# A change to a kernel

A Trainium2 kernel in raw Bass. Each change is traced through the code before it is run; then its result is given, and at the end why.

## The inputs

From the reference program:

~~~python
kernel_name = 'mk_recurrent_d2_jaxref_r8_f5a789'
~~~

The reference program's inputs, by name, type and shape:

~~~text
L0_attn_hidden_states: float32 [8, 1024, 128]
L0_attn_in_proj_w: float32 [512, 128]
L0_attn_conv_w: float32 [256, 4]
L0_attn_conv_b: float32 [256]
L0_attn_x_proj_w: float32 [96, 256]
L0_attn_dt_proj_w: float32 [256, 64]
L0_attn_dt_proj_b: float32 [256]
L0_attn_A_log: float32 [256, 16]
L0_attn_D: float32 [256]
L0_attn_out_proj_w: float32 [128, 256]
L0_ffn_expert_sel: float32 [16, 128]
L0_ffn_keys: float32 [16, 128, 32]
L0_ffn_values: float32 [16, 32, 128]
L0_ffn_route_scale: float32 [1]
L1_attn_W_left: float32 [256, 128]
L1_attn_conv_w: float32 [256, 1, 4]
L1_attn_conv_b: float32 [256]
L1_attn_W_delta: float32 [256, 256]
L1_attn_b_delta: float32 [256]
L1_attn_W_B: float32 [16, 256]
L1_attn_W_C: float32 [16, 256]
L1_attn_A_log: float32 [16]
L1_attn_W_right: float32 [256, 128]
L1_attn_ln_g: float32 [256]
L1_attn_ln_b: float32 [256]
L1_attn_W_out: float32 [128, 256]
L1_ffn_gate_w: float32 [8, 128]
L1_ffn_gate_b: float32 [8]
L1_ffn_expert_bias: float32 [8]
L1_ffn_w1: float32 [8, 128, 512]
L1_ffn_b1: float32 [8, 512]
L1_ffn_w2: float32 [8, 512, 128]
L1_ffn_b2: float32 [8, 128]
~~~

## The kernel

This version passes the check below. Parts that the changes do not touch are left out, as marked.

~~~python
from contextlib import ExitStack
import concourse.bass as bass
from concourse import mybir
ALU = mybir.AluOpType
ACT = mybir.ActivationFunctionType
AX = mybir.AxisListType
F32 = mybir.dt.float32
I32 = mybir.dt.int32
BF16 = mybir.dt.bfloat16
EXP_LN = "natural_log_exp_and_others"
P = 128
SEQS, LEN, DM = 8, 1024, 128
CH = 2
HALF = LEN // 2
TILES = LEN // P
NS = 16
UNITS = 2 * NS
TAPS = 4
RANK = 64
E0, K0, EH = 16, 4, 32
E1, FF = 8, 512
FB = FF // P
BLOCKS = LEN // P + E1 - 1
LAG = 2
AHEAD = 3
# ... lines 26 to 30 left out
def at_least(eng, sem, value):
    if isinstance(value, int) and value <= 0:
        return
    eng.wait_ge(sem, value)
def build(nc, T, out):
    ctx = ExitStack()
    with ctx:
        def sb(name, shape, dt=F32):
            return ctx.enter_context(nc.sbuf_tensor(name, shape, dt))
        def pb(name, n=512):
            return ctx.enter_context(nc.psum_tensor(name, [P, n], F32))
        def sem(name):
            return ctx.enter_context(nc.semaphore(name))
        x1_dram = T["x1"]
        ident = sb("ident", [P, P])
        part_rows = sb("part_rows", [96, 2 * NS])
        spread = sb("spread", [96, 2 * NS, P], BF16)
        in_w = sb("in_w", [P, 4 * P])
        conv_w = [sb(f"conv_w{l}", [P, CH, TAPS]) for l in range(2)]
        conv_b = [sb(f"conv_b{l}", [P, CH]) for l in range(2)]
        x_w = sb("x_w", [P, CH, RANK + 2 * NS])
        dt_w = sb("dt_w", [RANK, CH * P])
# ... lines 53 to 58 stand in the diff
        values = sb("values", [P, 4, DM])
        route = sb("route", [P, 1])
        delta_w = sb("delta_w", [P, CH, CH * P])
        side_w = sb("side_w", [P, 4 * P])
# ... lines 63 to 69 stand in the diff
        expert_bias = sb("expert_bias", [P, E1])
        before = sb("before", [P, P], BF16)
        ones = sb("ones", [P, P], BF16)
        tile_sizes = sb("tile_sizes", [P, E1, E1])
        tile_numbers = sb("tile_numbers", [P, BLOCKS, E1])
        idle = sb("idle", [P, 2])
        small = sb("small", [P, 4, 2 * NS])
        x_tok = sb("x_tok", [P, TILES, DM])
        x_back = sb("x_back", [P, TILES, DM])
        sum_tok = sb("sum_tok", [P, TILES, DM])
        g_tok = [sb(f"g_tok{q}", [P, TILES, DM]) for q in range(2)]
        stats = sb("stats", [P, TILES, 6])
        mv = sb("mv", [P, TILES, 2])
        rstd = sb("rstd", [P, TILES])
# ... lines 84 to 90 stand in the diff
        proj_rows = sb("proj_rows", [RANK + 2 * NS, LEN])
        parts = [sb(f"parts{q}", [96, LEN], BF16) for q in range(2)]
        rest = u[0:2 * NS, 0, :]
        mid = sb("mid", [2 * NS, LEN], BF16)
# ... lines 95 to 100 left out
        expert = [sb(f"expert{j}", [P, 2 * FF + FB + DM]) for j in range(2)]
# ... lines 102 to 107 left out
        block_y = [sb(f"block_y{j}", [P, DM]) for j in range(2)]
# ... lines 109 to 119 left out
        block_expert = [sb(f"block_expert{j}", [P, BLOCKS], I32) for j in range(2)]
        decay = [sb(f"decay{j}", [P, LEN]) for j in range(4)]
        hs = [sb(f"hs{j}", [P, LEN]) for j in range(2)]
        c_sb = [sb(f"c_sb{j}", [P, LEN]) for j in range(4)]
        weighted = [sb(f"weighted{j}", [P, LEN]) for j in range(4)]
        c_dram = [nc.dram_tensor(f"c_rows{q}", (NS, LEN), F32, kind="Internal").ap() for q in range(2)]
        sp_a = [x_tok[:, :, :].rearrange("p a b -> p (a b)"), xn[:, :, :].rearrange("p a b -> p (a b)")]
        sp_e = [conv_in[:, 0, TAPS:TAPS + LEN], sum_tok[:, :, :].rearrange("p a b -> p (a b)")]
        sp_t = conv_in[:, 1, TAPS:TAPS + LEN]
        one_col = hs[0][:, 0:CH * P].rearrange("p (c d) -> p c d", c=CH)
# ... lines 130 to 136 stand in the diff
        loaded = sem("loaded")
        prep = sem("prep")
        prep_act = sem("prep_act")
# ... lines 140 to 143 left out
        block_out = [sem(f"block_out{j}") for j in range(2)]
# ... lines 145 to 152 left out
        decay_ready = sem("decay_ready")
        inject_ready = sem("inject_ready")
        scanned = sem("scanned")
# ... lines 156 to 162 stand in the diff
        turned_stats = sem("turned_stats")
        ln_step = sem("ln_step")
        rstd_ready = sem("rstd_ready")
# ... lines 166 to 173 left out
        shifted, low_ready, log_ready, dt_ready = sem("shifted"), sem("low_ready"), sem("log_ready"), sem("dt_ready")
        u_ready, u_rest = sem("u_ready"), sem("u_rest")
        back_step1, back_done = sem("back_step1"), sem("back_done")
# ... lines 177 to 194 stand in the diff
            BLOCK += [(2 * i, f"T{i}", 0), (2 * i + 1, f"H{i}", 0), (2 * i + 2, f"Y{i}", 1)]
        def layer_at(seq):
            return None if seq < 0 or seq >= 2 * SEQS else int(seq >= SEQS)
        def uses(like):
            b, f = layer_at(like - 1), layer_at(like + 1)
            U = [(k, 0, n, j) for k, n, j in (BLOCK if layer_at(like) == 1 else [])] \
                + [(k, 1, n, j) for k, n, j in (BACK[b] if b is not None else [])] \
                + [(k, 2, n, j) for k, n, j in (FRONT[f] if f is not None else [])]
            return [(n, j) for k, _, n, j in sorted(U, key=lambda v: (v[0], v[1]))]
        BANKS = {like: [[n for n, b in uses(like) if b == j] for j in range(2)] for like in range(-1, 2 * SEQS + 1)}
# ... lines 205 to 210 left out
        def fill(pe, B, name):
            j, count = use(B, name)
            at_least(pe, free[j], count - 1)
            return side_ps[j], full[j]
        def taken(eng, B, name):
            j, count = use(B, name)
            eng.wait_ge(free[j], count)
        def take(eng, B, name):
            j, count = use(B, name)
            eng.wait_ge(full[j], count)
            return side_ps[j], free[j]
        def wait_apart(dve, sem, value):
            dve.wait_ge(sem, value)
            dve.tensor_copy(idle[:, 1:2], idle[:, 0:1])
# ... lines 225 to 251 left out
        def block_count(s, i):
            return PER_BODY[i % 2] * s + i // 2 + 1
# ... lines 254 to 261 left out
        def sp_blocks(sp, B, s, par, k):
            i = k // 2
            if k % 2 == 0 and 1 <= i <= BLOCKS:
                taken(sp, B, f"Y{i - 1}")
                sp.dma_start(T[f"sorted_y{par}"][(i - 1) * P:i * P, :], block_y[(i - 1) % 2][:, :])\
                    .then_inc(block_out[(i - 1) % 2], 16)
            if k % 2 == 0 and i + 1 < BLOCKS:
                sp_load_block(sp, B, s, par, i + 1)
        def pe_blocks(pe, B, s, k):
            i = k // 2
            if k % 2 == 0:
                if 1 <= i <= BLOCKS:
                    n = i - 1
                    taken(pe, B, f"H{n}")
# ... lines 276 to 283 stand in the diff
                    pe.transpose(bank[:, 0:P], block_x[i % 2][:, :], ident[:, :]).then_inc(done, 1)
            elif i < BLOCKS:
                pe.wait_ge(expert_in[i % 2], 16 * block_count(s, i))
                taken(pe, B, f"T{i}")
                bank, done = fill(pe, B, f"H{i}")
                for m in range(FB):
                    mm = pe.matmul(bank[:, m * P:(m + 1) * P], expert[i % 2][:, m * P:(m + 1) * P], block_xT[i % 2][:, :],
                                   start=True, stop=True)
# ... lines 292 to 317 stand in the diff
                s = front
                pool.wait_ge(experts_ready, s + 1)
                pool.wait_ge(zeroed, 16 * 2 * (BLOCKS - 1))
                for j in range(2):
                    at_least(pool, block_in[j], 16 * PER_BODY[j] * (s - 1))
            if back is not None and k == B_GATHER:
                for j in range(2):
                    pool.wait_ge(block_out[j], 16 * PER_BODY[j] * (back + 1))
        def pool_indirect(pool, front, back, par, k):
            if front is not None and S_SCATTER <= k < S_SCATTER + TILES // 2:
# ... lines 328 to 331 left out
            if back is not None and B_GATHER <= k < B_GATHER + TILES // 2:
                for n in range(2):
                    j = 2 * (k - B_GATHER) + n
                    pool.indirect_dma_start(g_tok[par][:, j, :], None, T[f"sorted_y{par}"],
                                            bass.IndirectOffsetOnAxis(slot_of[par][:, j:j + 1], 0)).then_inc(gathered, 16)
# ... lines 337 to 344 stand in the diff
            if k == S_PROJ[layer] + 1:
                r = RANK if layer == 0 else 0
                sp.wait_ge(rows_ready, 2 * g + 2)
                sp.dma_start(c_dram[q], proj_rows[r + NS:r + 2 * NS, :]).then_inc(c_stored, 16)
            if layer == 1 and k == UNITS - 1:
                sp_load_block(sp, B, s, q, 0)
        def pe_front(pe, B, layer, s, g, q, k):
            if k == S_TURN[layer]:
                pe.wait_ge(ln_step, 3 * g + 3)
                for n in range(2):
                    bank, done = fill(pe, B, f"tr{n}")
                    for j in range(4):
                        mm = pe.transpose(bank[:, j * P:(j + 1) * P], xn[:, 4 * n + j, :], ident[:, :])
                    mm.then_inc(done, 1)
            w = in_w if layer == 0 else side_w
            for c in range(CH):
                if k == S_X[layer][c]:
                    if c == 0:
                        taken(pe, B, "tr0")
                        taken(pe, B, "tr1")
                    for t in range(2):
                        bank, done = fill(pe, B, f"x{c}{t}")
                        pe.matmul(bank[:, :], w[:, c * P:(c + 1) * P], xnT[:, t * HALF:(t + 1) * HALF],
                                  start=True, stop=True).then_inc(done, 1)
            if k == S_LOGITS[layer]:
                bank, done = fill(pe, B, "logits")
                v, n = ((sel_w, E0), (gate_w, E1))[layer]
# ... lines 372 to 383 stand in the diff
                    bank, done = fill(pe, B, f"score{j}")
                    pe.matmul(bank[:, :], xnT[:, j * P:(j + 1) * P], keys[:, :], start=True, stop=True).then_inc(done, 1)
                if odd and j < TILES:
                    taken(pe, B, f"score{j}")
                    bank, done = fill(pe, B, f"turn{j}")
                    for m in range(4):
                        mm = pe.transpose(bank[:, m * P:(m + 1) * P], scored[j % 2][:, m * P:(m + 1) * P], ident[:, :])
                    mm.then_inc(done, 1)
                if not odd and 1 <= j <= TILES:
                    j -= 1
                    taken(pe, B, f"turn{j}")
                    bank, done = fill(pe, B, f"values{j}")
                    for m in range(4):
                        mm = pe.matmul(bank[:, 0:DM], scoredT[j % 2][:, m * P:(m + 1) * P],
                                       values[:, m, :], start=(m == 0), stop=(m == 3))
                    mm.then_inc(done, 1)
            if layer == 1 and k == S_RANKS:
# ... lines 401 to 408 left out
                for j in range(TILES):
                    mm = pe.matmul(bank[:, TILES * E1:(TILES + 1) * E1], ones[:, :], onehot[:, j, :],
                                   start=(j == 0), stop=(j == TILES - 1))
                mm.then_inc(done, 1)
            if k == S_PROJ[layer]:
                pe.wait_ge(silu_ready, g + 1)
                v, n = ((x_w, RANK + 2 * NS), (bc_w, 2 * NS))[layer]
                for t in range(2):
                    bank, done = fill(pe, B, f"proj{t}")
                    for c in range(CH):
                        mm = pe.matmul(bank[0:n, :], v[:, c, :], xl[q][:, c, t * HALF:(t + 1) * HALF],
                                       start=(c == 0), stop=(c == CH - 1))
                    mm.then_inc(done, 1)
            if k in (S_SP[layer], S_SP[layer] + 2):
# ... lines 423 to 425 left out
                for t in range(2):
                    bank, done = fill(pe, B, f"dt{c}{t}")
                    if layer == 0:
                        mm = pe.matmul(bank[:, :], dt_w[:, c * P:(c + 1) * P], proj_rows[0:RANK, t * HALF:(t + 1) * HALF],
                                       start=True, stop=True)
                    else:
                        for i in range(CH):
                            mm = pe.matmul(bank[:, :], delta_w[:, i, c * P:(c + 1) * P],
                                           xl[q][:, i, t * HALF:(t + 1) * HALF], start=(i == 0), stop=(i == CH - 1))
                    mm.then_inc(done, 1)
        def act_front(act, B, layer, s, g, q, k):
# ... lines 437 to 441 left out
            if k == S_TURN[layer]:
                for n in range(2):
                    bank, done = take(act, B, f"tr{n}")
                    act.activation(xnT[:, n * HALF:(n + 1) * HALF], bank[:, :], ACT.Copy).then_inc(done, 1)
            for c in range(CH):
                if k == S_X[layer][c]:
                    if c == 0:
                        at_least(act, conv_step, 8 * g)
                    for t in range(2):
                        bank, done = take(act, B, f"x{c}{t}")
                        act.activation(conv_in[:, c, TAPS - 1 + t * HALF:TAPS - 1 + (t + 1) * HALF], bank[:, :],
                                       ACT.Copy).then_inc(done, 1)
# ... lines 454 to 457 left out
            if layer == 0 and k >= S_FFN:
                j, odd = divmod(k - S_FFN, 2)
                if odd and j < TILES:
# ... lines 461 to 463 left out
                    act.activation(scoredT[j % 2], bank[:, :], ACT.Copy).then_inc(done, 1)
                if not odd and 1 <= j <= TILES:
# ... lines 466 to 469 left out
                    act.activation(g_tok[q][:, j, :], bank[:, 0:DM], ACT.Copy).then_inc(done, 1)
            if k == S_REST[layer] + 1:
                act.wait_ge(rest_ready, g + 1)
                act.activation(mid[:, :], rest, ACT.Copy).then_inc(mid_ready, 1)
                act.wait_ge(mid_ready, g + 1)
                act.activation(parts[q][2 * NS:4 * NS, :], mid[:, :], ACT.Copy).then_inc(mid_copied, 1)
            for c in range(CH):
                n = CH * g + c + 1
                if k == S_SP[layer] + 2 * c:
# ... lines 479 to 482 left out
                    for t in range(2):
                        cols = slice(t * HALF, (t + 1) * HALF)
                        bank, done = take(act, B, f"dt{c}{t}")
                        act.activation(sp_a[c][:, cols], bank[:, :], ACT.Abs, bias=dt_bs[layer][:, c:c + 1], scale=1 / GAMMA)
                        act.activation(dt[q][:, c, cols], bank[:, :], ACT.Relu, bias=dt_b[layer][:, c:c + 1]).then_inc(done, 1)
                if k == S_SP[layer] + 2 * c + 3:
                    act.wait_ge(shifted, n)
                    act.activation(sp_a[c], sp_t, ACT.Exp, scale=-GAMMA).then_inc(low_ready, 1)
            for c in range(CH):
                n = CH * g + c + 1
                if k == S_SP[layer] + 2 * c + 1:
                    taken(act, B, f"dt{c}0")
                    taken(act, B, f"dt{c}1")
                    act.activation(sp_e[c], sp_a[c], ACT.Exp, scale=-GAMMA).then_inc(abs_exp, 1)
                    act.wait_ge(abs_exp, n)
# ... lines 498 to 509 stand in the diff
                for c in range(CH):
                    i = act.activation(xl[q][:, c, :], xl[q][:, c, :], ACT.Silu, bias=conv_b[layer][:, c:c + 1])
                i.then_inc(silu_ready, 1)
                nc.scalar.preload_act_table_set(EXP_LN)
            if k == S_PROJ[layer]:
                r = RANK if layer == 0 else 0
                at_least(act, c_stored, 16 * g)
                at_least(act, b_ready, UNITS * (g - 1))
                for t in range(2):
                    cols = slice(t * HALF, (t + 1) * HALF)
                    bank, done = take(act, B, f"proj{t}")
                    act.activation(proj_rows[0:r + 2 * NS, cols], bank[0:r + 2 * NS, :], ACT.Copy).then_inc(rows_ready, 1)
                    act.activation(parts[q][0:2 * NS, cols], bank[r:r + 2 * NS, :], ACT.Copy).then_inc(done, 1)
        def dve_front(dve, B, layer, s, g, q, k):
            if k == S_STATS:
# ... lines 525 to 533 left out
                dve.tensor_scalar(rstd[:, :], mv[:, :, 1], EPS, None, ALU.add).then_inc(ln_step, 1)
# ... lines 535 to 542 left out
            if S_CONV[layer] <= k < S_CONV[layer] + 2 * TAPS:
# ... lines 544 to 546 left out
                if tap == 0:
# ... lines 548 to 553 left out
                    dve.tensor_scalar(xl[q][:, c, :], src, w, None, ALU.mult).then_inc(conv_step, 1)
                else:
                    dve.wait_ge(conv_step, 8 * g + TAPS * c + tap)
                    dve.scalar_tensor_tensor(xl[q][:, c, :], src, w, xl[q][:, c, :], ALU.mult,
                                             ALU.add).then_inc(conv_step, 1)
            if layer == 0 and k == S_GATE[0]:
                n = 9 * s
                taken(dve, B, "logits")
                dve.tensor_scalar(replaced[:, :, 0:E0], probs[:, :, 0:E0], 1.0, None, ALU.add).then_inc(gate_step0, 1)
# ... lines 563 to 570 left out
            if layer == 0 and k == S_GATE[0] + 1:
# ... lines 572 to 578 left out
                dve.scalar_tensor_tensor(share[:, :, :], replaced[:, :, 0:E0], 0.0, probs[:, :, 0:E0], ALU.is_lt,
                                         ALU.mult).then_inc(gate_step0, 1)
                dve.wait_ge(gate_step0, n + 6)
                dve.tensor_reduce(share_sum[:, :], share[:, :, :], AX.X, ALU.add).then_inc(gate_step0, 1)
# ... lines 583 to 587 left out
                dve.tensor_scalar(share_sum[:, :], share_sum[:, :], route[:, 0:1], None, ALU.mult).then_inc(gate_extra, 1)
                dve.wait_ge(gate_extra, 2 * s + 2)
                dve.tensor_tensor(share[:, :, :], share[:, :, :],
                                  share_sum[:, :].unsqueeze(2).to_broadcast([P, TILES, E0]), ALU.mult).then_inc(gate_step0, 1)
            if layer == 0 and S_FFN <= k < S_FFN + 2 * TILES and (k - S_FFN) % 2 == 0:
# ... lines 593 to 598 left out
                dve.scalar_tensor_tensor(scored[j % 2].rearrange("p (e h) -> p e h", h=EH),
                                         bank[:, :].rearrange("p (e h) -> p e h", h=EH), 0.0,
                                         share[:, j, :].unsqueeze(2).to_broadcast([P, E0, EH]),
                                         ALU.max, ALU.mult).then_inc(done, 1)
            if layer == 1 and k == S_GATE[1]:
# ... lines 604 to 606 left out
                dve.tensor_tensor(logits, bank[:, 0:TILES * E1].rearrange("p (j e) -> p j e", e=E1),
                                  gate_b[:, :].unsqueeze(1).to_broadcast([P, TILES, E1]), ALU.add).then_inc(done, 1)
                taken(dve, B, "logits")
                dve.tensor_tensor(logits, logits,
                                  expert_bias[:, :].unsqueeze(1).to_broadcast([P, TILES, E1]), ALU.add).then_inc(gate_step1, 1)
# ... lines 612 to 617 left out
            if layer == 1 and k == S_GATE[1] + 1:
# ... lines 619 to 621 left out
                    i = dve.match_replace(replaced[:, j, 0:2 * E1 - 1], wanted[:, j, 8:16], probs[:, j, E1:3 * E1 - 1],
                                          -SENTINEL)
                i.then_inc(gate_step1, 1)
# ... lines 625 to 636 stand in the diff
                n = 4 * s
                bank, _ = take(dve, B, "ranks")
# ... lines 639 to 641 left out
                dve.tensor_reduce(blocks_of[:, :], marks[:, 0:E1, :], AX.X, ALU.add).then_inc(slot_step, 1)
                dve.wait_ge(slot_step, n + 2)
                dve.tensor_tensor_scan(block_end[:, :], ones_e[:, :], blocks_of[:, :], 0.0, ALU.mult,
                                       ALU.add).then_inc(slot_step, 1)
# ... lines 646 to 649 left out
                dve.scalar_tensor_tensor(place[:, :, :], first_slot[:, :].unsqueeze(1).to_broadcast([P, TILES, E1]), float(P),
                                         bank[:, 0:TILES * E1].rearrange("p (j e) -> p j e", e=E1), ALU.mult,
                                         ALU.add).then_inc(done, 1)
                taken(dve, B, "ranks")
                dve.tensor_tensor(place[:, :, :], place[:, :, :], onehot[:, :, :], ALU.mult).then_inc(place_step, 1)
                dve.wait_ge(place_step, 2 * s + 1)
                dve.tensor_reduce(place_sum[:, :], place[:, :, :], AX.X, ALU.add).then_inc(place_step, 1)
# ... lines 657 to 659 left out
            if layer == 1 and k == S_RANKS + 1:
# ... lines 661 to 664 left out
                dve.tensor_reduce(expert_f[:, :], marks[:, :, :], AX.X, ALU.add).then_inc(expert_step, 1)
# ... lines 666 to 676 left out
            if k == S_REST[layer] + 2:
                dve.wait_ge(mid_ready, g + 1)
                dve.wait_ge(rest_ready, g + 1)
                dve.tensor_tensor(parts[q][4 * NS:6 * NS, :], rest, mid[:, :], ALU.subtract).then_inc(lo_ready, 1)
            if k == S_U[layer]:
                if layer == 1:
                    dve.wait_ge(clipped, CH * s + 1)
                else:
                    dve.wait_ge(dt_ready, CH * g + 1)
# ... lines 686 to 688 left out
                dve.tensor_tensor(u[:, 0, :], dt[q][:, 0, :], xl[q][:, 0, :], ALU.mult).then_inc(u_ready, 1)
# ... lines 690 to 697 left out
        def none(g, k):
            return isinstance(g, int) and (g < 0 or g >= 2 * SEQS)
        def count(g, k):
            return g * UNITS + (k + 1)
        def c_count(g, k):
            return 16 * (g * (UNITS // 4) + k // 4 + 1)
        def sp_core(sp, g, k, p, like):
            gc, kc = unit(g, k, -AHEAD)
            if not none(gc, kc) and not (like == -1 and k < UNITS - AHEAD):
                if kc == 0:
                    sp.wait_ge(c_stored, 16 * (gc + 1))
                at_least(sp, weighted_ready, count(gc, kc) - 4)
# ... lines 710 to 716 stand in the diff
                n = kb % NS
                if kb == 0:
                    pe.wait_ge(mid_copied, gb + 1)
                    pe.wait_ge(lo_ready, gb + 1)
                at_least(pe, scanned, count(gb, kb) - 2)
                for t in range(2):
                    cols = slice(t * HALF, (t + 1) * HALF)
                    mm = pe.matmul(b_ps[kb % 2][:, cols], spread[:, n, :], parts[side][:, cols], start=True, stop=True)
                mm.then_inc(b_ready, 1)
# ... lines 726 to 737 stand in the diff
            if not none(ga, ka) and not (like == -1 and k < UNITS - AHEAD):
                own = ka >= AHEAD
                layer = layer_at(like if own else like + 1)
                c, n = divmod(ka, NS)
                at_least(act, scanned, count(ga, ka) - 4)
                if n == 0:
                    if layer == 1:
                        act.wait_ge(clipped, CH * (ga - SEQS) + c + 1)
                    else:
                        act.wait_ge(dt_ready, CH * ga + c + 1)
                act.activation(decay[ka % 4][:, :], dt[p if own else 1 - p][:, c, :], ACT.Exp,
                               scale=A[layer][:, c, n:n + 1]).then_inc(decay_ready, 1)
        def dve_core(dve, g, k, p):
# ... lines 751 to 757 left out
            dve.wait_ge(b_ready, count(g, k))
            dve.tensor_tensor(b_ps[k % 2][:, :], u[:, c, :], b_ps[k % 2][:, :], ALU.mult).then_inc(inject_ready, 1)
            dve.wait_ge(decay_ready, count(g, k))
            at_least(dve, weighted_ready, count(g, k) - 2)
            dve.wait_ge(inject_ready, count(g, k))
            dve.tensor_tensor_scan(hs[k % 2][:, :], decay[k % 4][:, :], b_ps[k % 2][:, :], 0.0, ALU.mult, ALU.add)\
                .then_inc(scanned, 1)
        def pool_core(pool, g, k):
            pool.wait_ge(scanned, count(g, k))
            pool.wait_ge(c_in[k % 4], c_count(g, k))
            at_least(pool, summed, count(g, k) - 4)
            pool.tensor_tensor(weighted[k % 4][:, :], hs[k % 2][:, :], c_sb[k % 4][:, :], ALU.mult)\
                .then_inc(weighted_ready, 1)
        def pool_u(pool, g, p, layer):
            if layer == 1:
                pool.wait_ge(clipped, CH * (g - SEQS) + CH)
            else:
                pool.wait_ge(dt_ready, CH * g + CH)
            at_least(pool, scanned, count(g, -1))
            pool.tensor_tensor(u[:, 1, :], dt[p][:, 1, :], xl[p][:, 1, :], ALU.mult).then_inc(u_rest, 1)
        def pool_front(pool, layer, g, q, k):
            for c in range(CH):
# ... lines 780 to 801 stand in the diff
                        cols = slice((4 * n + j) * P, (4 * n + j + 1) * P)
                        for c in range(CH):
# ... lines 804 to 818 stand in the diff
                dve.wait_ge(g_ready, g + 1)
                for n in range(2):
                    tiles = slice(4 * n, 4 * n + 4)
# ... lines 822 to 859 stand in the diff
                taken(dve, B, "out1")
                dve.wait_ge(g_ready, g + 1)
                dve.tensor_tensor(sum_tok[:, :, :], sum_tok[:, :, :], g_tok[p][:, :, :], ALU.mult).then_inc(back_step1, 1)
        def pool_back(pool, B, layer, s, g, k):
            if k == (11, 18)[layer]:
                if layer == 0:
# ... lines 866 to 872 stand in the diff
            if k == S_Z[layer]:
                if layer == 1:
                    act.wait_ge(gathered, 16 * TILES * (s + 1))
# ... lines 876 to 883 stand in the diff
        def layer_of(g, static):
            return 0 if static < SEQS else 1
        def over_bodies(eng, body):
            body(-1, -1)
            body(0, 0)
            for layer in range(2):
                first = SEQS * layer + 1
                with eng.Fori(0, (SEQS - 2) // 2) as i:
# ... lines 892 to 900 left out
        def _(sp):
# ... lines 902 to 909 left out
            sp.dma_start(A[1][:, 0, :], T["A_log1"].rearrange("(a n) -> a n", a=1).to_broadcast([P, NS])).then_inc(loaded, 16)
# ... lines 911 to 930 left out
            sp.wait_ge(stored, 16 * (2 * SEQS + 2))
        @block.tensor
        def _(pe):
            pe.wait_ge(loaded, N_LOADS)
            pe.wait_ge(prep, PREP_ONES)
            for c in range(CH):
                mm = pe.matmul(side_ps[1][:, 0:DM], one_col[:, c, :], out_w[1][:, c, :], start=(c == 0), stop=(c == CH - 1))
            mm.then_inc(prep_pe, 1)
            pe.wait_ge(prep, PREP_GAIN)
            for c in range(CH):
                mm = pe.matmul(side_ps[1][:, DM:2 * DM], one_col[:, c, :], out_w[1][:, c, :], start=(c == 0), stop=(c == CH - 1))
            mm.then_inc(prep_pe, 1)
# ... lines 943 to 949 stand in the diff
                        pe_blocks(pe, (g, like), g - SEQS, k)
                    if like >= 1:
                        layer, s = local(g - 1, like - 1)
                        pe_back(pe, (g, like), layer, s, g - 1, (like - 1) % 2, k)
                    if like + 1 < 2 * SEQS:
# ... lines 955 to 958 left out
        def _(act):
# ... lines 960 to 964 left out
            act.activation(small[:, 0, 0:NS], A[1][:, 0, :], ACT.Abs).then_inc(prep_act, 1)
            act.wait_ge(prep_act, 2)
            act.activation(small[:, 1, 0:NS], small[:, 0, 0:NS], ACT.Exp, scale=-1.0).then_inc(prep_act, 1)
            act.wait_ge(prep_act, 3)
            act.activation(small[:, 3, 0:NS], small[:, 1, 0:NS], ACT.Copy, bias=1.0).then_inc(prep_act, 1)
            act.wait_ge(prep_act, 4)
            act.activation(small[:, 2, 0:NS], small[:, 3, 0:NS], ACT.Ln).then_inc(prep_act, 1)
            act.wait_ge(prep, PREP_ALL)
# ... lines 973 to 985 left out
        def _(dve):
            step = [0]
            def link(i):
                step[0] += 1
                i.then_inc(prep, 1)
                dve.wait_ge(prep, step[0])
            link(dve.memset(zeros[:, :], 0.0))
            dve.wait_ge(loaded, N_LOADS)
            link(dve.memset(one_col[:, :, :], 0.0))
            for c in range(CH):
                link(dve.tensor_scalar(one_col[:, c, :], one_col[:, c, :], ln_b[:, c:c + 1], None, ALU.add))
            assert step[0] == PREP_ONES
            dve.wait_ge(prep_pe, 1)
            for c in range(CH):
                link(dve.tensor_scalar(out_w[1][:, c, :], out_w[1][:, c, :], ln_g[:, c:c + 1], None, ALU.mult))
            link(dve.memset(one_col[:, :, :], 1.0))
# ... lines 1002 to 1008 stand in the diff
            link(dve.memset(idle[:, :], 0.0))
            link(dve.memset(probs[:, :, :], SENTINEL))
            link(dve.memset(wanted[:, :, :], SENTINEL))
            link(dve.memset(conv_in[:, :, 0:TAPS - 1], 0.0))
            link(dve.tensor_copy(spread[:, :, :], part_rows[:, :].unsqueeze(2).to_broadcast([96, 2 * NS, P])))
            dve.wait_ge(prep_act, 5)
            link(dve.tensor_scalar(A[0][:, :, :], A[0][:, :, :], -1.0, None, ALU.mult))
            link(dve.scalar_tensor_tensor(small[:, 3, 0:NS], small[:, 3, 0:NS], -1.0, small[:, 1, 0:NS], ALU.add,
                                          ALU.subtract))
            link(dve.tensor_tensor(small[:, 3, 0:NS], small[:, 2, 0:NS], small[:, 3, 0:NS], ALU.subtract))
            link(dve.scalar_tensor_tensor(small[:, 3, 0:NS], A[1][:, 0, :], 0.0, small[:, 3, 0:NS], ALU.max, ALU.add))
            for c in range(CH):
                link(dve.tensor_scalar(A[1][:, c, :], small[:, 3, 0:NS], -1.0, None, ALU.mult))
            assert step[0] == PREP_ALL, step[0]
            def body(g, like):
# ... lines 1024 to 1034 stand in the diff
                    if like == 2 * SEQS and k > LAST_BACK:
                        return
                    if like + 1 < 2 * SEQS:
# ... lines 1038 to 1041 left out
        def _(pool):
            def body(g, like):
                for k in range(UNITS):
# ... lines 1045 to 1049 left out
                    if layer_at(like - 1) is not None:
                        layer, s = local(g - 1, like - 1)
                        pool_back(pool, (g, like), layer, s, g - 1, k)
                    if 0 <= like < 2 * SEQS and k == 1:
                        pool_u(pool, g, like % 2, layer_at(like))
                    if like + 1 < 2 * SEQS:
                        layer, s = local(g + 1, like + 1)
                        pool_front(pool, layer, g + 1, (like + 1) % 2, k)
                    pool_indirect(pool, front, back, (like + 1) % 2, k)
            over_bodies(pool, body)
# ... lines 1060 to 1066 stand in the diff
    import concourse.bacc as bacc
    from concourse.bass_utils import run_bass_kernel_spmd
    w = {k: np.asarray(v) for k, v in inputs.items()}
    def halves(a):
        return a.reshape((CH, P) + a.shape[1:]).swapaxes(0, 1)
    data = {
        "x": w["L0_attn_hidden_states"].reshape(SEQS * LEN, DM),
        "ident": np.eye(P, dtype=np.float32),
        "part_rows": np.tile(np.eye(2 * NS, dtype=np.float32), (3, 1)),
# ... lines 1076 to 1124 left out
~~~

## The check

Each version is built for the chip and then run in the instruction-level simulator with its race detector on. The run must end, and the outputs must be finite and agree with the reference within bounds. A version can fail by a data race, a semaphore race, a deadlock, NaN or inf, wrong values, a read of memory that it has not written, or a refusal by the build. The simulator fills memory that was never written with NaN and refuses most reads of bytes that still belong to an earlier tile. The race detector takes semaphore waits and drains, with what follows from them, as order. Queue order serves between TensorE's matmuls and transposes, except in the row-tile case below; on another engine it does not order a compute instruction's write after an earlier compute instruction's read, whatever the distance. It also counts as data races, when nothing orders them, two engines on one PSUM bank and 32-partition quadrant, reads included; two matmuls from different row tiles of one tiling mode into one bank and quadrant; and two Pool instructions in which different Q7 cores both read or both write the same 16 partitions, the cores being counted from each operand's start partition. A wait on an engine's compute instruction covers its earlier compute instructions. Most reads of SBUF or PSUM bytes last written under another tensor's name are refused, padding included.

## Change 1, to the kernel above

~~~diff
--- before.py
+++ after.py
@@ -53,6 +53,8 @@
         dt_b = [sb(f"dt_b{l}", [P, CH]) for l in range(2)]
         A = [sb(f"A{l}", [P, CH, NS]) for l in range(2)]
         skip_d = sb("skip_d", [P, CH])
+        diag_d = sb("diag_d", [P, CH, P])
+        ones_row = sb("ones_row", [1, P])
         out_w = [sb(f"out_w{l}", [P, CH, DM]) for l in range(2)]
         sel_w = sb("sel_w", [P, E0])
         keys = sb("keys", [P, E0 * EH])
@@ -63,7 +65,6 @@
         bc_w = sb("bc_w", [P, CH, 2 * NS])
         ln_g = sb("ln_g", [P, CH])
         ln_b = sb("ln_b", [P, CH])
-        gain_sum = sb("gain_sum", [P, DM])
         bias_out = sb("bias_out", [P, DM])
         gate_w = sb("gate_w", [P, E1])
         gate_b = sb("gate_b", [P, E1])
@@ -84,7 +85,7 @@
         xnT = sb("xnT", [P, LEN])
         conv_in = sb("conv_in", [P, CH, LEN + TAPS])
         xl = [sb(f"xl{q}", [P, CH, LEN]) for q in range(2)]
-        zs = [sb(f"zs{q}", [P, CH, LEN]) for q in range(2)]
+        zs = [sb(f"zs{q}", [P, TILES, CH * P]) for q in range(2)]
         dt = [sb(f"dt{q}", [P, CH, LEN]) for q in range(2)]
         u = sb("u", [P, CH, LEN])
         xn = sb("xn", [P, TILES, DM])
@@ -130,7 +131,6 @@
         out_stats = sb("out_stats", [P, TILES, 6])
         out_mv = sb("out_mv", [P, TILES, 2])
         out_r = sb("out_r", [P, TILES])
-        out_nm = sb("out_nm", [P, TILES])
         b_ps = [pb(f"b_ps{j}", LEN) for j in range(2)]
         y_ps = pb("y_ps", LEN)
         side_ps = [pb(f"side_ps{j}") for j in range(2)]
@@ -156,7 +156,6 @@
         weighted_ready = sem("weighted_ready")
         summed = sem("summed")
         y_taken = sem("y_taken")
-        evac = sem("evac")
         full = [sem(f"side_full{j}") for j in range(2)]
         free = [sem(f"side_free{j}") for j in range(2)]
         back_sum = sem("back_sum")
@@ -177,18 +176,18 @@
         back_act = sem("back_act")
         FRONT = [
             [(4, "tr0", 0), (4, "tr1", 1), (5, "x00", 0), (5, "x01", 1), (6, "x10", 0), (6, "x11", 1), (6, "logits", 0),
-             (7, "z00", 0), (7, "z01", 1), (7, "z10", 0), (7, "z11", 1)]
+             (7, "z0", 0), (7, "z1", 1), (7, "z2", 0), (7, "z3", 1)]
             + [(10 + 2 * j, f"score{j}", 0) for j in range(TILES)] + [(11 + 2 * j, f"turn{j}", 1) for j in range(TILES)]
             + [(12 + 2 * j, f"values{j}", 1) for j in range(TILES)]
             + [(19, "proj0", 0), (19, "proj1", 1)]
             + [(21, "dt00", 0), (21, "dt01", 1), (23, "dt10", 0), (23, "dt11", 1)],
             [(7, "tr0", 1), (7, "tr1", 0), (9, "x00", 1), (9, "x01", 0), (9, "logits", 1), (12, "x10", 0), (12, "x11", 0),
-             (13, "ranks", 1), (15, "z00", 1), (15, "z01", 0), (15, "z10", 1), (15, "z11", 0),
+             (13, "ranks", 1), (15, "z0", 1), (15, "z1", 0), (15, "z2", 1), (15, "z3", 0),
              (21, "proj0", 1), (21, "proj1", 0), (23, "dt00", 1), (23, "dt01", 0), (25, "dt10", 1), (25, "dt11", 0)],
         ]
         BACK = [
-            [(9, "out0", 0), (9, "out1", 1)],
-            [(3, "turned0", 1), (3, "turned1", 0), (5, "turned2", 1), (5, "turned3", 0), (11, "out0", 1), (11, "out1", 0)],
+            [(3, "yT0", 0), (3, "yT1", 1), (3, "yT2", 0), (3, "yT3", 1), (8, "out0", 0), (8, "out1", 1)],
+            [(3, "yT0", 1), (3, "yT1", 0), (3, "yT2", 1), (3, "yT3", 0), (5, "out0", 1), (5, "out1", 0)],
         ]
         BLOCK = []
         for i in range(BLOCKS):
@@ -276,8 +275,9 @@
                     bank, done = fill(pe, B, f"Y{n}")
                     for m in range(FB):
                         mm = pe.matmul(bank[:, 0:DM], hidden[n % 2][:, m * P:(m + 1) * P],
-                                       expert[n % 2][:, FF + m * DM:FF + (m + 1) * DM], start=(m == 0), stop=(m == FB - 1))
-                    mm.then_inc(done, 1)
+                                       expert[n % 2][:, FF + m * DM:FF + (m + 1) * DM], start=(m == 0), stop=False)
+                    pe.matmul(bank[:, 0:DM], ones_row[:, :], expert[n % 2][0:1, 2 * FF + FB:2 * FF + FB + DM],
+                              start=False, stop=True).then_inc(done, 1)
                 if i < BLOCKS:
                     pe.wait_ge(block_in[i % 2], 16 * block_count(s, i))
                     bank, done = fill(pe, B, f"T{i}")
@@ -292,26 +292,22 @@
                 mm.then_inc(done, 1)
         def act_blocks(act, B, s, k):
             i = k // 2
+            if k % 2 == 0 and 1 <= i <= BLOCKS:
+                n = i - 1
+                at_least(act, block_out[n % 2], 16 * (block_count(s, n) - 1))
+                bank, done = take(act, B, f"Y{n}")
+                act.activation(block_y[n % 2][:, :], bank[:, 0:DM], ACT.Copy).then_inc(done, 1)
             if i >= BLOCKS:
                 return
             if k % 2 == 0:
                 bank, done = take(act, B, f"T{i}")
                 act.activation(block_xT[i % 2][:, :], bank[:, 0:P], ACT.Copy).then_inc(done, 1)
             else:
-                if i >= 2:
-                    take(act, B, f"Y{i - 2}")
                 bank, done = take(act, B, f"H{i}")
                 for m in range(FB):
                     a = act.activation(hidden[i % 2][:, m * P:(m + 1) * P], bank[:, m * P:(m + 1) * P], ACT.Relu,
                                        bias=expert[i % 2][:, 2 * FF + m:2 * FF + m + 1])
                 a.then_inc(done, 1)
-        def dve_blocks(dve, B, s, k):
-            i = k // 2 - 1
-            if k % 2 == 0 and 0 <= i < BLOCKS:
-                at_least(dve, block_out[i % 2], 16 * (block_count(s, i) - 1))
-                bank, done = take(dve, B, f"Y{i}")
-                dve.tensor_tensor(block_y[i % 2][:, :], bank[:, 0:DM], expert[i % 2][:, 2 * FF + FB:2 * FF + FB + DM],
-                                  ALU.add).then_inc(done, 1)
         S_SCATTER, B_GATHER = 16, 1
         def pool_waits(pool, front, back, k):
             if front is not None and k == S_SCATTER:
@@ -337,8 +333,8 @@
         S_LOAD, S_STATS, S_RSTD, S_NORM, S_TURN = 0, 1, 2, 3, (4, 7)
         S_CONV, S_X, S_LOGITS = (9, 12), ((5, 6), (9, 12)), (6, 9)
         S_GATE = (7, 9)
-        S_Z, S_SILU, S_PROJ, S_REST, S_SP, S_U = (7, 15), (18, 20), (19, 21), (20, 22), (21, 23), (27, 29)
-        S_FFN, S_RANKS, S_OUT = 10, 13, (9, 11)
+        S_Z, S_SILU, S_PROJ, S_REST, S_SP, S_U = (7, 15), (18, 20), (19, 21), (20, 22), (21, 23), (28, 30)
+        S_FFN, S_RANKS, S_OUT, S_YT = 10, 13, (8, 5), 3
         def sp_front(sp, B, layer, s, g, q, k):
             if k == S_LOAD:
                 sp_load_x(sp, layer, s, g)
@@ -372,12 +368,13 @@
                 for j in range(TILES):
                     mm = pe.matmul(bank[:, n * j:n * j + n], xnT[:, j * P:(j + 1) * P], v[:, :], start=True, stop=True)
                 mm.then_inc(done, 1)
-            for c in range(CH):
-                for t in range(2):
-                    if k == S_Z[layer]:
-                        bank, done = fill(pe, B, f"z{c}{t}")
-                        pe.matmul(bank[:, :], w[:, (CH + c) * P:(CH + c + 1) * P], xnT[:, t * HALF:(t + 1) * HALF],
-                                  start=True, stop=True).then_inc(done, 1)
+            if k == S_Z[layer]:
+                for b in range(TILES // 2):
+                    bank, done = fill(pe, B, f"z{b}")
+                    for j in range(2):
+                        mm = pe.matmul(bank[:, j * CH * P:(j + 1) * CH * P], xnT[:, (2 * b + j) * P:(2 * b + j + 1) * P],
+                                       w[:, CH * P:2 * CH * P], start=True, stop=True)
+                    mm.then_inc(done, 1)
             if layer == 0 and k >= S_FFN:
                 j, odd = divmod(k - S_FFN, 2)
                 if not odd and j < TILES:
@@ -498,12 +495,10 @@
                     act.activation(sp_t, sp_e[c], ACT.Ln, bias=1.0, scale=KAPPA).then_inc(low_ln, 1)
                     act.activation(sp_e[c], sp_e[c], ACT.Ln, bias=1.0).then_inc(high_ln, 1)
             if k == S_Z[layer]:
-                if layer == 0:
-                    at_least(act, evac, 2 * (g - 1))
-                for c in range(CH):
-                    for t in range(2):
-                        bank, done = take(act, B, f"z{c}{t}")
-                        act.activation(zs[q][:, c, t * HALF:(t + 1) * HALF], bank[:, :], ACT.Silu).then_inc(done, 1)
+                for b in range(TILES // 2):
+                    bank, done = take(act, B, f"z{b}")
+                    act.activation(zs[q][:, 2 * b:2 * b + 2, :], bank[:, :].rearrange("p (j d) -> p j d", j=2), ACT.Silu)\
+                        .then_inc(done, 1)
                 nc.scalar.preload_act_table_set(EXP_LN)
             if k == S_SILU[layer]:
                 act.wait_ge(conv_step, 8 * g + 8)
@@ -625,12 +620,12 @@
                 dve.wait_ge(gate_step1, n + 4)
                 dve.tensor_scalar(onehot[:, :, :], replaced[:, :, 0:E1], -SENTINEL, None, ALU.is_le).then_inc(gate_step1, 1)
             for c in range(CH):
-                if k == S_SP[layer] + 2 * c + 3:
+                if k == S_SP[layer] + 2 * c + 4:
                     dve.wait_ge(high_ln, CH * g + c + 1)
                     dve.wait_ge(low_ready, CH * g + c + 1)
                     dve.scalar_tensor_tensor(sp_e[c], sp_e[c], -LN_ERROR, sp_a[c], ALU.add, ALU.max).then_inc(log_ready, 1)
             for c in range(CH):
-                if layer == 1 and k == S_SP[1] + 2 * c + 5:
+                if layer == 1 and k == S_SP[1] + 2 * c + 6:
                     dve.wait_ge(dt_ready, CH * g + c + 1)
                     dve.tensor_scalar(dt[q][:, c, :], dt[q][:, c, :], 1e-4, 10.0, ALU.max, ALU.min).then_inc(clipped, 1)
             if layer == 1 and k == S_RANKS:
@@ -710,7 +705,7 @@
                 side = p if kc >= AHEAD else 1 - p
                 n = kc % NS
                 sp.dma_start(c_sb[kc % 4][:, :], c_dram[side][n:n + 1, :].to_broadcast([P, LEN])).then_inc(c_in[kc % 4], 16)
-        def pe_core(pe, g, k, p):
+        def pe_core(pe, g, k, p, like):
             gb, kb = unit(g, k, -1)
             if not none(gb, kb):
                 side = p if kb else 1 - p
@@ -726,12 +721,19 @@
             gr, kr = unit(g, k, LAG)
             if not none(gr, kr):
                 c, n = divmod(kr, NS)
-                pe.wait_ge(weighted_ready, count(gr, kr))
+                layer = layer_at(like if k >= LAG else like - 1)
+                own = p if k >= LAG else 1 - p
                 if n == 0:
                     at_least(pe, y_taken, gr * 2 + c)
-                for t in range(2):
-                    cols = slice(t * HALF, (t + 1) * HALF)
-                    mm = pe.matmul(y_ps[:, cols], ident[:, :], weighted[kr % 4][:, cols], start=(n == 0), stop=(n == NS - 1))
+                    for j in range(TILES if layer == 0 else 0):
+                        cols = slice(j * P, (j + 1) * P)
+                        pe.matmul(y_ps[:, cols], xl[own][:, c, cols], diag_d[:, c, :], start=(j % 4 == 0), stop=False,
+                                  skip_group_check=True)
+                pe.wait_ge(weighted_ready, count(gr, kr))
+                for j in range(TILES):
+                    cols = slice(j * P, (j + 1) * P)
+                    mm = pe.matmul(y_ps[:, cols], weighted[kr % 4][:, cols], ident[:, :], is_transpose=True,
+                                   start=(layer == 1 and n == 0 and j % 4 == 0), stop=(n == NS - 1), skip_group_check=True)
                 mm.then_inc(summed, 1)
         def act_core(act, g, k, p, like):
             ga, ka = unit(g, k, -AHEAD)
@@ -780,22 +782,18 @@
                 if k == S_SP[layer] + 2 * c + 2:
                     pool.wait_ge(low_ln, CH * g + c + 1)
                     pool.tensor_tensor(sp_t, sp_t, sp_a[c], ALU.add).then_inc(shifted, 1)
-                if k == S_SP[layer] + 2 * c + 4:
+                if k == S_SP[layer] + 2 * c + 5:
                     pool.wait_ge(log_ready, CH * g + c + 1)
                     pool.tensor_tensor(dt[q][:, c, :], dt[q][:, c, :], sp_e[c], ALU.add).then_inc(dt_ready, 1)
-        def dve_take_y(dve, g, c, p, layer):
+        def dve_take_y(dve, g, c, p):
             dve.wait_ge(summed, count(g, c * NS + NS - 1))
-            if layer == 0:
-                dve.scalar_tensor_tensor(xl[p][:, c, :], xl[p][:, c, :], skip_d[:, c:c + 1], y_ps[:, :],
-                                         ALU.mult, ALU.add).then_inc(y_taken, 1)
-                dve.wait_ge(y_taken, 2 * g + c + 1)
-                dve.tensor_tensor(xl[p][:, c, :], xl[p][:, c, :], zs[p][:, c, :], ALU.mult).then_inc(evac, 1)
-            else:
-                dve.tensor_tensor(xl[p][:, c, :], zs[p][:, c, :], y_ps[:, :], ALU.mult).then_inc(y_taken, 1)
+            d = slice(c * P, (c + 1) * P)
+            dve.tensor_tensor(zs[p][:, :, d], zs[p][:, :, d], y_ps[:, :].rearrange("p (j d) -> p j d", d=P), ALU.mult)\
+                .then_inc(y_taken, 1)
         def pe_back(pe, B, layer, s, g, p, k):
             if k == S_OUT[layer]:
-                if layer == 0:
-                    pe.wait_ge(evac, 2 * g + 2)
+                for n in (2, 3):
+                    taken(pe, B, f"yT{n}")
                 for n in range(2):
                     bank, done = fill(pe, B, f"out{n}")
                     for j in range(4):
@@ -804,15 +802,13 @@
                             mm = pe.matmul(bank[:, j * DM:(j + 1) * DM], xl[p][:, c, cols], out_w[layer][:, c, :],
                                            start=(c == 0), stop=(c == CH - 1))
                     mm.then_inc(done, 1)
-            if layer == 1 and k in (3, 5):
-                if k == 3:
-                    pe.wait_ge(y_taken, 2 * g + 2)
-                for n in (0, 1) if k == 3 else (2, 3):
-                    bank, done = fill(pe, B, f"turned{n}")
-                    for j in range(2):
-                        for c in range(CH):
-                            mm = pe.transpose(bank[:, (2 * j + c) * P:(2 * j + c + 1) * P],
-                                              xl[p][:, c, (2 * n + j) * P:(2 * n + j + 1) * P], ident[:, :])
+            if k == S_YT:
+                pe.wait_ge(y_taken, 2 * g + 2)
+                for n in range(4):
+                    c, t = divmod(n, 2)
+                    bank, done = fill(pe, B, f"yT{n}")
+                    for j in range(4):
+                        mm = pe.transpose(bank[:, j * P:(j + 1) * P], zs[p][:, 4 * t + j, c * P:(c + 1) * P], ident[:, :])
                     mm.then_inc(done, 1)
         def dve_back(dve, B, layer, s, g, p, k):
             if layer == 0 and k == S_OUT[0]:
@@ -822,38 +818,27 @@
                     bank, done = take(dve, B, f"out{n}")
                     dve.tensor_tensor(sum_tok[:, tiles, :], bank[:, :].rearrange("p (j d) -> p j d", d=DM),
                                       g_tok[p][:, tiles, :], ALU.mult).then_inc(done, 1)
-            if layer == 1 and k in (3, 5):
-                for n in (0, 1) if k == 3 else (2, 3):
-                    bank, done = take(dve, B, f"turned{n}")
-                    for j in range(2):
-                        i = dve.bn_stats(out_stats[:, 2 * n + j, :], bank[:, 2 * j * P:2 * (j + 1) * P])
-                    i.then_inc(done, 1)
-            if layer == 1 and k == 5:
-                for n in (2, 3):
-                    taken(dve, B, f"turned{n}")
-                dve.tensor_copy(idle[:, 1:2], idle[:, 0:1])
+            if layer == 1 and k == 2:
+                dve.wait_ge(y_taken, 2 * g + 2)
+                for j in range(TILES):
+                    i = dve.bn_stats(out_stats[:, j, :], zs[p][:, j, :])
+                i.then_inc(back_sum, 1)
+                wait_apart(dve, back_sum, s + 1)
                 for j in range(TILES):
                     i = dve.bn_aggr(out_mv[:, j, :], out_stats[:, j, :])
                 i.then_inc(back_step1, 1)
-                dve.wait_ge(back_step1, 4 * s + 1)
+                dve.wait_ge(back_step1, 3 * s + 1)
                 dve.tensor_scalar(out_r[:, :], out_mv[:, :, 1], EPS, None, ALU.add).then_inc(back_step1, 1)
-            if layer == 1 and k == 8:
-                dve.wait_ge(back_act, 2 * s + 2)
-                dve.scalar_tensor_tensor(out_nm[:, :], out_mv[:, :, 0], -1.0, out_r[:, :], ALU.mult, ALU.mult)\
-                    .then_inc(back_step1, 1)
-                dve.wait_ge(back_step1, 4 * s + 3)
-                for j in range(TILES):
-                    i = dve.scalar_tensor_tensor(sum_tok[:, j, :], gain_sum[:, :], out_nm[:, j:j + 1], bias_out[:, :],
-                                                 ALU.mult, ALU.add)
-                i.then_inc(back_sum, 1)
             for n in range(2 if layer == 1 and k == S_OUT[1] else 0):
                 if n == 0:
-                    dve.wait_ge(back_sum, s + 1)
+                    dve.wait_ge(back_act, 2 * s + 2)
+                    if layer_at(B[1]) is not None:
+                        dve.wait_ge(dt_ready, CH * (g + 2))
                 bank, done = take(dve, B, f"out{n}")
                 for j in range(4):
                     m = 4 * n + j
                     i = dve.scalar_tensor_tensor(sum_tok[:, m, :], bank[:, j * DM:(j + 1) * DM],
-                                                 out_r[:, m:m + 1], sum_tok[:, m, :], ALU.mult, ALU.add)
+                                                 out_r[:, m:m + 1], bias_out[:, :], ALU.mult, ALU.add)
                 i.then_inc(done, 1)
             if layer == 1 and k == 17:
                 taken(dve, B, "out0")
@@ -866,7 +851,7 @@
                     taken(pool, B, "out0")
                     taken(pool, B, "out1")
                 else:
-                    pool.wait_ge(back_step1, 4 * s + 4)
+                    pool.wait_ge(back_step1, 3 * s + 3)
                 pool.wait_ge(x_back_in, 16 * (g + 1))
                 pool.tensor_tensor(x_back[:, :, :], x_back[:, :, :], sum_tok[:, :, :], ALU.add).then_inc(back_done, 1)
         def act_back(act, B, layer, s, g, p, k):
@@ -876,8 +861,13 @@
                 act.activation(g_tok[p][:, :, :], g_tok[p][:, :, :], ACT.Silu).then_inc(g_ready, 1)
                 if layer_at(B[1] + 1) != layer:
                     nc.scalar.preload_act_table_set(EXP_LN)
-            if layer == 1 and k == 7:
-                act.wait_ge(back_step1, 4 * s + 2)
+            if k == S_YT:
+                for n in range(4):
+                    c, t = divmod(n, 2)
+                    bank, done = take(act, B, f"yT{n}")
+                    act.activation(xl[p][:, c, t * HALF:(t + 1) * HALF], bank[:, :], ACT.Copy).then_inc(done, 1)
+            if layer == 1 and k == S_YT:
+                act.wait_ge(back_step1, 3 * s + 2)
                 act.activation(out_r[:, :], out_r[:, :], ACT.Ln).then_inc(back_act, 1)
                 act.wait_ge(back_act, 2 * s + 1)
                 act.activation(out_r[:, :], out_r[:, :], ACT.Exp, scale=-0.5).then_inc(back_act, 1)
@@ -943,7 +933,7 @@
             pe.wait_ge(prep, PREP_ALL)
             def body(g, like):
                 for k in range(UNITS):
-                    pe_core(pe, g, k, like % 2)
+                    pe_core(pe, g, k, like % 2, like)
                     if like == 2 * SEQS and k > LAST_BACK:
                         return
                     if layer_at(like) == 1:
@@ -1002,7 +992,12 @@
             assert step[0] == PREP_GAIN
             dve.wait_ge(prep_pe, 2)
             link(dve.tensor_copy(bias_out[:, :], side_ps[1][:, 0:DM]))
-            link(dve.tensor_copy(gain_sum[:, :], side_ps[1][:, DM:2 * DM]))
+            for c in range(CH):
+                link(dve.scalar_tensor_tensor(out_w[1][:, c, :], side_ps[1][:, DM:2 * DM], -1.0 / (CH * P), out_w[1][:, c, :],
+                                              ALU.mult, ALU.add))
+            for c in range(CH):
+                link(dve.tensor_scalar(diag_d[:, c, :], ident[:, :], skip_d[:, c:c + 1], None, ALU.mult))
+            link(dve.memset(ones_row[:, :], 1.0))
             for l in range(2):
                 link(dve.tensor_scalar(dt_bs[l][:, :], dt_b[l][:, :], 1 / GAMMA, None, ALU.mult))
             link(dve.memset(ones_e[:, :], 1.0))
@@ -1024,11 +1019,9 @@
                 for k in range(UNITS):
                     dve_core(dve, g, k, like % 2)
                     if like >= 1 and k == LAG - 1:
-                        dve_take_y(dve, g - 1, 1, (like - 1) % 2, int(like - 1 >= SEQS))
+                        dve_take_y(dve, g - 1, 1, (like - 1) % 2)
                     if 0 <= like < 2 * SEQS and k == NS + LAG - 1:
-                        dve_take_y(dve, g, 0, like % 2, int(like >= SEQS))
-                    if layer_at(like) == 1:
-                        dve_blocks(dve, (g, like), g - SEQS, k)
+                        dve_take_y(dve, g, 0, like % 2)
                     if like >= 1:
                         layer, s = local(g - 1, like - 1)
                         dve_back(dve, (g, like), layer, s, g - 1, (like - 1) % 2, k)
@@ -1060,7 +1053,7 @@
 PREP_ZERO = 1
 PREP_ONES = PREP_ZERO + 1 + CH
 PREP_GAIN = PREP_ONES + CH + 1
-PREP_ALL = PREP_GAIN + 10 + 4 + CH
+PREP_ALL = PREP_GAIN + 14 + 4 + CH
 def kernel(**inputs):
     import ml_dtypes
     import numpy as np
~~~

### Trace

1. Hunks in order.
   - Buffers: `diag_d` [P,2,P] and `ones_row` [1,P] added; `gain_sum`, `out_nm` and semaphore `evac` gone; `zs` becomes token-major [P,8,256].
   - Tables: `z0..z3` replace `z00..z11`; `yT0..yT3` at k=3; `out` at k=8 (layer 0) and k=5 (layer 1).
   - Blocks: `Y` gets its bias by a K=1 matmul and ACT evacuates it; `dve_blocks` goes.
   - Stages: S_U (28,30); log +4, dt add +5, clip +6.
   - z matmuls and Silu are token-major.
   - `pe_core`: diagonal skip matmuls, then transposes that accumulate into `y_ps`.
   - `dve_take_y`, `pe_back`, `dve_back`, `act_back` rewritten; `back_step1` has 3 steps per sequence.
   - Prep: `out_w[1]` centred, `diag_d`, `ones_row`; PREP_ALL uses 14.

2. Prep count. Removed: one link (`gain_sum`). Added: 2 for `out_w[1]`, 2 for `diag_d`, 1 for `ones_row`. Net +4, and 10 becomes 14. The new links run after `prep_pe` 2, so PE has finished reading `out_w[1]`. The centring takes `side_ps[1]` (PSUM) and `out_w[1]` (SBUF): one PSUM tensor input. `ident` and `skip_d` lie behind N_LOADS. PE waits PREP_ALL before the bodies, so `ones_row` and `diag_d` are written first.

3. Space. New: 1024 + 512 bytes; freed: 512 + 32. Growth is 992 bytes per partition. Too many declarations are left out to form a total.

4. Bias matmul. `ones_row` [1,128] transposed times row 0 of the expert bias gives [128,128], the bias on every token row. Columns: 2*FF+FB = 1028 to 1156, the old operand's. The group starts at m=0 and the increment now rides on the last matmul, once per fill. Does K=1 make a second row tile of the same mode beside the K=128 matmuls? Those use the full array, so it is not two row tiles of one tiling mode, and they sit on one in-order queue.

5. Removed wait `take(act, B, f"Y{i - 2}")` protected `hidden[i%2]`. ACT at k=2i now takes Y{i-1}, whose full count is later than Y{i-2}; the write of `hidden[i%2]` at k=2i+1 follows. i=14: Y13 is taken at k=28, H14 at 29, and Y14 at k=30 before the `i >= BLOCKS` return. `block_y` keeps its `block_out` wait, and SP reloads `expert` only after `taken` Y. Closed.

6. Bank order. Layer 1 at k=3: H1 (bank 0), then yT0 (1), yT1 (0), yT2 (1), yT3 (0). PE runs blocks, back, front, matching the sort. At k=5: H2 (0), out0 (1), out1 (0). ACT must take blocks before back; its body calls are left out. Layer 0 at k=3: banks 0,1,0,1, then tr0/tr1 at k=4, z at 7, out at 8. With back 0 and front 1: tr at 7, out at 8, x at 9. Each fill waits for the preceding free, so mixed consumers stay ordered.

7. z. Each bank holds two 256-column outputs, both start=True. The second clears bits and not data, as the Trainium skill's PSUM page says, and nothing accumulates afterwards. The Silu view [P,2,256] matches `zs[q][:, 2b:2b+2, :]`. The `evac` wait is removed: who still reads `zs[q]` of g-1? PE's yT transposes (ACT takes all four at k=3), DVE's gating (PE waited `y_taken` 2g+2), and DVE's `bn_stats` (ACT waits `back_step1` 3s+2). All precede k=7 or 15 on ACT.

8. `y_ps` is two banks. Layer 0: diagonal matmuls j=0 and 4 start, clearing a bank each; j=1..3 and 5..7 find clear bits and overwrite. Sixteen units of transposes with start=False then add. Layer 1: n=0, j=0 and 4 start, the rest overwrite, and n≥1 adds. Does a transpose add? The Trainium skill's PSUM page limits "never accumulates" to 1- and 2-byte elements, and says fp32 transposes set the bits; `weighted` and `ident` are fp32. That supports adding, though it does not state it outright for trn2. Orientation: `xl.T @ diag` is token × channel times skip, and `weighted.T` is the same layout.

9. Which `xl`? n=0 occurs only at k=2 and 18, where own=p. Start of a group waits `y_taken` 2g (k=2) or 2g+1 (k=18); DVE supplies these at k=1 and 17. Body 16 skips k≥2 since g=16 is none. `xl[p]` is overwritten by ACT at k=3 of the next body, after yT full, after `y_taken` 2g+2, after all diagonal reads. The silu write was awaited by PE at S_PROJ.

10. Back path. yT n = (c,t) transposes tiles 4t+j into channel × token, which ACT stores at t*512: the layout `out` reads. PE waits yT2 and yT3; ACT's earlier copies are covered. The next conv writes `xl` at k=9 or 12, after DVE has taken out0/out1 at k=8 or 5. Closed.

11. Norm. (y-mean)W = y(W - colsum/256), and the scale 1/(CH*P) is 1/256 with colsum taken after the gain. `bn_stats` reads 256 channels per tile. `back_step1`: aggr 3s+1, add 3s+2, product 3s+3; the waits agree. `back_act` 2s+2 comes at k=3 and is needed at k=5.

12. `sum_tok` is `sp_e[1]`, read by Pool at k=28 or 30 of the previous body. Layer 1's `out` at k=5 waits `dt_ready` CH*(g+2), with g one behind: the right sequence. Layer 0 at k=8 has `weighted_ready` count-2, later on Pool than that add. Closed.

13. Shifted stages, layer 1: ACT low 26,28; log 27,29; Pool add 28,30; clip 29,31; u at 30. ACT core at k=29 waits for clip c=0, issued by DVE at k=29. DVE there needs decay 29 (ACT k=26) and low/high of c=1 (ACT 28, 26), all issued earlier. No cycle. `pool_u` at k=1 gets clip 31. Layer 0: 25,27; 26,28; u at 28.

14. Weighing: the printed counts, banks and orders close. The riskiest new access is the fp32 transpose accumulating into `y_ps` with start=False; the group is read only after `summed`. What remains is the unseen ACT call order, the space total, and that accumulation. The forecast is a pass.

Verdict before the run: it passes the check (chance of passing: 76 in 100).

### Result

The version passed the check. It also gave the right result on a Trainium2 chip.

## Why change 1 passed

A near version deadlocked:

~~~text
DeadlockException: Deadlock detected!
simulate(): machine quiescent with 5 timeline(s) still parked — deadlock:
  The program has branches, so an instruction said to be still to come may never run.
  Core 0: DVE is stuck at I-15042 (EventSemaphore, just before kernel.py:839): dt_ready (Sem156) is 32 and must be >= 34. Everything found on this core that adds to it has run; PL I-16741 (TensorTensor, kernel.py:787) is the last in program order.
  Core 0: SP is stuck at I-2145 (DMACopy, kernel.py:249): back_done (Sem160) is 15 and must be >= 16. PL I-16938 (TensorTensor, kernel.py:855) would add 1, but comes 1 instruction after I-16937, where PL is stuck.
[cut]
~~~

From that version to this one:

~~~diff
--- before.py
+++ after.py
@@ -833,5 +833,6 @@
                 if n == 0:
                     dve.wait_ge(back_act, 2 * s + 2)
-                    at_least(dve, dt_ready, CH * (g + 2))
+                    if layer_at(B[1]) is not None:
+                        dve.wait_ge(dt_ready, CH * (g + 2))
                 bank, done = take(dve, B, f"out{n}")
                 for j in range(4):
~~~

The delicate place is layer 1's output on DVE, now at k=5. It writes `sum_tok`, and `sp_e[1]` is those same bytes, which Pool still reads in `pool_front` at k = 23+2+5 = 30 of the body before. `dve.wait_ge(dt_ready, CH * (g + 2))` orders that read before the write. In body 15, g is 14 and the target is 32, the count after all sixteen sequences.

Body 16 finishes sequence 15, and there is no next sequence. The formula would ask for 2·(15+2) = 34, but each of 16 sequences adds only CH = 2, so `dt_ready` ends at 32. `if layer_at(B[1]) is not None` closes this: for like 16 `layer_at` returns None and the wait is not issued. None is needed, since no later front writes or reads `sp_e[1]`.

The near version had `at_least(dve, dt_ready, CH * (g + 2))`, which skips only integers at or below 0. Its message shows exactly this: "dt_ready (Sem156) is 32 and must be >= 34", with everything that adds to it already run. SP's wait for `back_done` at 15 of 16 is likely a consequence: Pool's last back step comes after DVE's output. The deciding rule is from the code and the message: a wait target must not exceed the total of increments.

The trace in hindsight. The forecast was right. Step 12 found the decisive alias, `sum_tok` as `sp_e[1]`, and the wait that orders it. It closed on "the right sequence" without trying body 16, where the target would be 34 against 32, and never named the `layer_at(B[1])` guard. That is the gap, an omission. Step 6 left ACT's body order open. Step 9's skip of body 16 rests on `unit`, whose lines are left out. The pass and the correct chip result settle step 14's doubts: the space fits, and ACT's call order does not block. Step 8 left open whether the fp32 transpose adds into `y_ps` on trn2; the correct chip result supports that it does.

To carry over. When a wait on the next sequence's count is added to a software-pipelined loop, evaluate its target in the last body and compare it with the semaphore's final total, as well as checking that it orders the aliased buffer in the middle bodies.
